# A change to a kernel

A Trainium2 kernel in Tile for eight cores. Each change is traced through the code before it is run; then its result is given, and at the end why.

## The inputs

From the reference program:

~~~python
kernel_name = 'mk_macaron_d1_jaxref_r8_4d0f70'
~~~

The reference program's inputs, by name, type and shape, before any split over the cores:

~~~text
L0_attn_x: bfloat16 [16, 512, 128]
L0_attn_norm_w: bfloat16 [4, 128]
L0_attn_Win: bfloat16 [4, 128, 512]
L0_attn_conv_w: bfloat16 [4, 256, 4]
L0_attn_conv_b: bfloat16 [4, 256]
L0_attn_Wx: bfloat16 [4, 256, 96]
L0_attn_Wdt: bfloat16 [4, 64, 256]
L0_attn_bdt: bfloat16 [4, 256]
L0_attn_A_log: bfloat16 [4, 256, 16]
L0_attn_Dp: bfloat16 [4, 256]
L0_attn_Wblk: bfloat16 [4, 256, 128]
L0_attn_Wout: bfloat16 [128, 128]
L0_attn_bout: bfloat16 [128]
L0_ffn_Ws: bfloat16 [128, 8]
L0_ffn_bs: bfloat16 [8]
L0_ffn_Wg: bfloat16 [8, 128, 344]
L0_ffn_Wu: bfloat16 [8, 128, 344]
L0_ffn_Wd: bfloat16 [8, 344, 128]
~~~

## The kernel

This version passes the check below.

~~~python
import concourse.bass as bass
from concourse import mybir
F32 = mybir.dt.float32
BF = mybir.dt.bfloat16
U32 = mybir.dt.uint32
AF = mybir.ActivationFunctionType
ALU = mybir.AluOpType
ENG = mybir.EngineType
NL = 4
NS = 16
T = 512
SEQ = 2
FCH = [(0, 128), (128, 128), (256, 88)]
NE = 8
EPS = 1e-5
def input_shard_spec():
    return {"L0_attn_x": (("core_a", "core_b", "hbm"), None, None)}
def kernel(tc, ins, outs):
    nc = tc.nc
    out = outs[0]
    I = {k[3:]: v for k, v in ins.items()}
    from contextlib import ExitStack
    with ExitStack() as st:
        cst = st.enter_context(tc.sbuf_pool(name="cst", bufs=1))
        wk = st.enter_context(tc.sbuf_pool(name="wk", bufs=2))
        ps = st.enter_context(tc.psum_pool(name="ps", bufs=1))
        dr = st.enter_context(tc.tile_pool(name="dr", bufs=2, space=bass.MemoryType.DRAM))
        V, S, G, P = nc.vector, nc.scalar, nc.gpsimd, nc.tensor
        def m_tile(name, shape=(128, T), dt=F32):
            return ps.tile(list(shape), dt, name=name, tag="m", bufs=3)
        def db_tile(name, shape=(128, T), dt=F32):
            return ps.tile(list(shape), dt, name=name, tag="db", bufs=3)
        def y_tile(name, shape=(128, T), dt=F32):
            return ps.tile(list(shape), dt, name=name, tag="y", bufs=2)
        xin = cst.tile([128, SEQ, 4, 128], BF, name="xin")
        x_v = I["attn_x"][:, :, :].rearrange("s (p t) d -> s p t d", p=128)
        for s in range(SEQ):
            nc.sync.dma_start(out=xin[:, s], in_=x_v[s])
        Ws = cst.tile([128, NE], BF, name="Ws")
        nc.sync.dma_start(out=Ws[:], in_=I["ffn_Ws"][:, :])
        bsb = cst.tile([128, NE], BF, name="bsb")
        nc.sync.dma_start(out=bsb[:], in_=I["ffn_bs"][:][None, :].to_broadcast([128, NE]))
        Wg = cst.tile([128, NE, 344], BF, name="Wg")
        Wu = cst.tile([128, NE, 344], BF, name="Wu")
        Wd = cst.tile([128, NE, 3, 128], BF, name="Wd")
        wg_v = I["ffn_Wg"][:, :, :].rearrange("e d f -> d e f")
        wu_v = I["ffn_Wu"][:, :, :].rearrange("e d f -> d e f")
        for h in range(4):
            nc.sync.dma_start(out=Wg[:, 2 * h:2 * h + 2], in_=wg_v[:, 2 * h:2 * h + 2])
            nc.sync.dma_start(out=Wu[:, 2 * h:2 * h + 2], in_=wu_v[:, 2 * h:2 * h + 2])
        nc.sync.dma_start(out=Wd[:, :, 0], in_=I["ffn_Wd"][:, 0:128, :].rearrange("e f d -> f e d"))
        nc.sync.dma_start(out=Wd[:, :, 1], in_=I["ffn_Wd"][:, 128:256, :].rearrange("e f d -> f e d"))
        nc.sync.dma_start(out=Wd[0:88, :, 2], in_=I["ffn_Wd"][:, 256:344, :].rearrange("e f d -> f e d"))
        Win = cst.tile([128, NL, 512], BF, name="Win")
        nc.sync.dma_start(out=Win[:], in_=I["attn_Win"][:, :, :].rearrange("l d f -> d l f"))
        vecs = cst.tile([32, 128], BF, name="vecs")
        V.memset(vecs[:], 0.0)
        nc.sync.dma_start(out=vecs[0:4], in_=I["attn_norm_w"][:, :])
        nc.sync.dma_start(out=vecs[4:12], in_=I["attn_conv_b"][:, :].rearrange("l (c p) -> (l c) p", p=128))
        nc.sync.dma_start(out=vecs[12:20], in_=I["attn_Dp"][:, :].rearrange("l (c p) -> (l c) p", p=128))
        nc.sync.dma_start(out=vecs[20:21], in_=I["attn_bout"][:][None, :])
        cw = wk.tile([128, NL, 256, 4], BF, name="cw", tag="D")
        nc.sync.dma_start(out=cw[:], in_=I["attn_conv_w"][:, :, :].rearrange("l c k -> (l c k)")[None, :].to_broadcast([128, NL * 1024]).rearrange("p (l c k) -> p l c k", l=NL, k=4))
        Wx = cst.tile([128, NL, 2, 96], BF, name="Wx")
        nc.sync.dma_start(out=Wx[:], in_=I["attn_Wx"][:, :, :].rearrange("l (c p) f -> p l c f", p=128))
        Wdt = cst.tile([128, NL, 256], BF, name="Wdt")
        V.memset(Wdt[:], 0.0)
        nc.sync.dma_start(out=Wdt[0:64], in_=I["attn_Wdt"][:, :, :].rearrange("l r f -> r l f"))
        nc.sync.dma_start(out=Wdt[96:97], in_=I["attn_bdt"][:, :][None, :, :])
        Alog = cst.tile([128, NL, 2, NS], BF, name="Alog")
        nc.sync.dma_start(out=Alog[:], in_=I["attn_A_log"][:, :, :].rearrange("l (c p) n -> p l c n", p=128))
        Wb = cst.tile([128, NL, 2, 128], BF, name="Wb")
        nc.sync.dma_start(out=Wb[:], in_=I["attn_Wblk"][:, :, :].rearrange("l (c p) f -> p l c f", p=128))
        Wo = cst.tile([128, 128], BF, name="Wo")
        nc.sync.dma_start(out=Wo[:], in_=I["attn_Wout"][:, :])
        onesf = cst.tile([128, 128], F32, name="onesf")
        V.memset(onesf[:], 1.0)
        idf = cst.tile([128, 128], F32, name="idf")
        G.affine_select(idf[:], onesf[:], pattern=[[1, 128]], compare_op=ALU.is_equal, fill=0.0, base=0, channel_multiplier=-1)
        idb = cst.tile([128, 128], BF, name="idb")
        V.tensor_copy(idb[:], idf[:])
        cen = cst.tile([128, 128], F32, name="cen")
        V.tensor_scalar(cen[:], idf[:], -1.0 / 128, None, ALU.add)
        avg = cst.tile([128, 128], BF, name="avg")
        V.memset(avg[:], 1.0 / 128)
        eps = cst.tile([128, 1], F32, name="eps")
        V.memset(eps[:], EPS)
        one1 = cst.tile([128, 1], F32, name="one1")
        V.memset(one1[:], 1.0)
        iot = cst.tile([128, NE], F32, name="iot")
        G.iota(iot[:], pattern=[[1, NE]], base=0, channel_multiplier=0, allow_small_or_imprecise_dtypes=True)
        xd = []
        for s in range(SEQ):
            t = cst.tile([128, T], BF, name=f"xd{s}")
            V.memset(t[:], 0.0)
            V.memset(t[96:97, :], 1.0)
            xd.append(t)
        xnp = []
        for s in range(SEQ):
            t = cst.tile([128, 4 + T], BF, name=f"xnp{s}")
            V.memset(t[:, 0:4], 0.0)
            xnp.append(t)
        hres = [cst.tile([128, T], F32, name=f"h{s}") for s in range(SEQ)]
        x0 = [cst.tile([128, T], F32, name=f"x0{s}") for s in range(SEQ)]
        x1 = [cst.tile([128, T], F32, name=f"x1{s}") for s in range(SEQ)]
        x2 = x0
        mine = [cst.tile([128, 4, 128], BF, name=f"mine{s}") for s in range(SEQ)]
        st.enter_context(tc.manual_schedule(engines={ENG.PE, ENG.Activation, ENG.DVE, ENG.Pool}))
        def perm(ap):
            return ap.rearrange("d (t p) -> d t p", t=4)
        def nat(ap):
            return ap.rearrange("d (p t) -> d t p", t=4)
        def load_x(s):
            pt = m_tile("pt", (128, 4, 128), BF)
            for t in range(4):
                P.transpose(pt[:, t, :], xin[:, s, t, :], idb[:])
            S.activation(x0[s][:], pt[:].rearrange("d t p -> d (t p)"), AF.Copy)
        def layernorm(src, dst, view):
            cp = db_tile("cp")
            P.matmul(cp[:], cen[:], src[:], start=True, stop=True)
            sq = wk.tile([128, T], BF, name="sq")
            S.activation(sq[:], cp[:], AF.Square)
            vp = m_tile("vp")
            P.matmul(vp[:], avg[:], sq[:], start=True, stop=True)
            rs = wk.tile([128, T], F32, name="rs")
            S.activation(rs[:], vp[:], AF.Ln, bias=eps[:])
            S.activation(rs[:], rs[:], AF.Exp, scale=-0.5)
            if view is None:
                V.tensor_tensor(dst, cp[:], rs[:], ALU.mult)
            else:
                V.tensor_tensor(dst, view(cp[:]), view(rs[:]), ALU.mult)
        def router(xn):
            lp = m_tile("lp", (128, 4, NE))
            for t in range(4):
                P.matmul(lp[:, t, :], xn[:, t * 128:t * 128 + 128], Ws[:], start=True, stop=True)
            lg = wk.tile([128, 4, NE], F32, name="lg")
            V.tensor_tensor(lg[:], lp[:], bsb[:, None, :].to_broadcast([128, 4, NE]), ALU.add)
            mx = wk.tile([128, 4, 8], F32, name="mx")
            ix = wk.tile([128, 4, 8], U32, name="ix")
            for t in range(4):
                V.max(mx[:, t, :], lg[:, t, :])
                V.max_index(ix[:, t, :], mx[:, t, :], lg[:, t, :])
            ixf = wk.tile([128, 4, 2], F32, name="ixf")
            V.tensor_copy(ixf[:], ix[:, :, 0:2])
            dd = wk.tile([128, 4], F32, name="dd")
            V.tensor_tensor(dd[:], mx[:, :, 0], mx[:, :, 1], ALU.subtract)
            th = wk.tile([128, 4], F32, name="th")
            S.activation(th[:], dd[:], AF.Tanh, scale=0.5)
            pr = wk.tile([128, 2, 4], F32, name="pr")
            V.tensor_scalar(pr[:, 0, :], th[:], 0.25, 0.25, ALU.mult, ALU.add)
            V.tensor_scalar(pr[:, 1, :], th[:], -0.25, 0.25, ALU.mult, ALU.add)
            c0 = wk.tile([128, 4, NE], F32, name="c0")
            c1 = wk.tile([128, 4, NE], F32, name="c1")
            cb = wk.tile([128, 4, NE], BF, name="cb")
            io = iot[:, None, :].to_broadcast([128, 4, NE])
            for k, c in ((0, c0), (1, c1)):
                V.tensor_tensor(c[:], io, ixf[:, :, k:k + 1].to_broadcast([128, 4, NE]), ALU.is_equal)
                V.tensor_tensor(c[:], c[:], pr[:, k, :, None].to_broadcast([128, 4, NE]), ALU.mult)
            V.tensor_tensor(cb[:], c0[:], c1[:], ALU.add)
            return cb
        def ffn(xn, cb):
            acc = y_tile("acc")
            work = [(e, c) for e in range(NE) for c in range(3)]
            xs = {}
            sg = {}
            up = {}
            hT = {}
            def scale_x(e):
                cp = m_tile("cbp")
                for t in range(4):
                    P.matmul(cp[:, t * 128:t * 128 + 128], cb[:, t, e:e + 1].to_broadcast([128, 128]), idb[:], start=True, stop=True)
                xs[e] = wk.tile([128, T], BF, name="xs", bufs=3)
                V.tensor_tensor(xs[e][:], xn[:], cp[:], ALU.mult)
            def gate(i):
                e, c = work[i]
                f0, fw = FCH[c]
                gp = m_tile("gp")
                P.matmul(gp[0:fw], Wg[:, e, f0:f0 + fw], xn[:], start=True, stop=True)
                sg[i] = wk.tile([128, T], BF, name="sg", bufs=4)
                S.activation(sg[i][0:fw], gp[0:fw], AF.Silu)
                up[i] = db_tile("up")
                P.matmul(up[i][0:fw], Wu[:, e, f0:f0 + fw], xs[e][:], start=True, stop=True)
            def mul(i):
                e, c = work[i]
                f0, fw = FCH[c]
                hT[i] = wk.tile([128, T], BF, name="hT", bufs=5)
                V.tensor_tensor(hT[i][0:fw], sg[i][0:fw], up[i][0:fw], ALU.mult)
            def down(i):
                e, c = work[i]
                f0, fw = FCH[c]
                P.matmul(acc[:], Wd[0:fw, e, c, :], hT[i][0:fw], start=(i == 0), stop=(i == len(work) - 1))
            scale_x(0)
            for i in range(len(work) + 3):
                if i < len(work):
                    if i % 3 == 0 and work[i][0] + 1 < NE:
                        scale_x(work[i][0] + 1)
                    gate(i)
                if 1 <= i < len(work) + 1:
                    mul(i - 1)
                if i >= 3:
                    down(i - 3)
            return acc
        xn1 = [cst.tile([128, T], BF, name=f"xn1{s}") for s in range(SEQ)]
        for s in range(SEQ):
            load_x(s)
        for s in range(SEQ):
            layernorm(x0[s], xn1[s][:], None)
        vp = db_tile("vecp", (128, 32), BF)
        P.transpose(vp[:], vecs[:], idb[0:32, 0:32])
        vec = cst.tile([128, 32], F32, name="vec")
        V.tensor_copy(vec[:], vp[:])
        A = cst.tile([128, NL, 2, NS], F32, name="A")
        S.activation(A[:], Alog[:], AF.Exp)
        G.tensor_scalar(A[:], A[:], -1.0, None, ALU.mult)
        Wn = Win
        Wc = cst.tile([128, NL, 4, 256], BF, name="Wc")
        for l in range(NL):
            G.tensor_tensor(Wn[:, l, :], Win[:, l, :], vec[:, l:l + 1].to_broadcast([128, 512]), ALU.mult)
            for k in range(4):
                G.tensor_tensor(Wc[:, l, k, :], Wn[:, l, 0:256], cw[:, l, :, k], ALU.mult)
        dD = cst.tile([128, NL * 2, 128], BF, name="dD")
        G.affine_select(dD[:], vec[:, 12:20, None].to_broadcast([128, 8, 128]), pattern=[[0, 8], [1, 128]], compare_op=ALU.is_equal, fill=0.0, base=0, channel_multiplier=-1)
        cbs = [router(xn1[s]) for s in range(SEQ)]
        for s in range(SEQ):
            acc = ffn(xn1[s], cbs[s])
            V.tensor_tensor(x1[s][:], x0[s][:], acc[:], ALU.add)
        for s in range(SEQ):
            layernorm(x1[s], nat(hres[s][:]), perm)
        class Job:
            pass
        def pre(s, l):
            j = Job()
            j.s, j.l = s, l
            h = hres[s]
            sq = wk.tile([128, T], BF, name="sq")
            S.activation(sq[:], h[:], AF.Square)
            yield j
            vp = m_tile("vp")
            P.matmul(vp[:], avg[:], sq[:], start=True, stop=True)
            rs = wk.tile([128, T], F32, name="rs")
            S.activation(rs[:], vp[:], AF.Ln, bias=eps[:])
            S.activation(rs[:], rs[:], AF.Exp, scale=-0.5)
            yield j
            xn = xnp[s]
            V.tensor_tensor(xn[:, 4:], h[:], rs[:], ALU.mult)
            yield j
            j.xc = wk.tile([128, 2, T], BF, name="xc")
            j.zs = wk.tile([128, 2, T], BF, name="zs")
            cps = []
            for c in range(2):
                cp = m_tile("cvp")
                for k in range(4):
                    P.matmul(cp[:], Wc[:, l, k, c * 128:c * 128 + 128], xn[:, 1 + k:1 + k + T], start=(k == 0), stop=(k == 3))
                cps.append(cp)
            zp0 = m_tile("zp")
            P.matmul(zp0[:], Wn[:, l, 256:384], xn[:, 4:], start=True, stop=True)
            yield j
            for c in range(2):
                S.activation(j.xc[:, c, :], cps[c][:], AF.Silu, bias=vec[:, 4 + l * 2 + c:5 + l * 2 + c])
            S.activation(j.zs[:, 0, :], zp0[:], AF.Silu)
            zp1 = m_tile("zp")
            P.matmul(zp1[:], Wn[:, l, 384:512], xn[:, 4:], start=True, stop=True)
            S.activation(j.zs[:, 1, :], zp1[:], AF.Silu)
            yield j
            xp = m_tile("xp")
            for c in range(2):
                P.matmul(xp[0:64], Wx[:, l, c, 0:64], j.xc[:, c, :], start=(c == 0), stop=(c == 1))
            cp = m_tile("cp2")
            for c in range(2):
                P.matmul(cp[0:16], Wx[:, l, c, 80:96], j.xc[:, c, :], start=(c == 0), stop=(c == 1))
            bp = m_tile("bp", (128, 4, NS))
            for t in range(4):
                for c in range(2):
                    P.matmul(bp[:, t, :], j.xc[:, c, t * 128:t * 128 + 128], Wx[:, l, c, 64:80], start=(c == 0), stop=(c == 1))
            S.activation(xd[s][0:64], xp[0:64], AF.Copy)
            Csb = wk.tile([16, T], BF, name="Csb")
            S.activation(Csb[:], cp[0:16], AF.Copy)
            Bt = wk.tile([128, 4, NS], BF, name="Bt")
            S.activation(Bt[:], bp[:], AF.Copy)
            yield j
            cd = dr.tile([NS, T], BF, name="cd")
            nc.sync.dma_start(out=cd[:], in_=Csb[:])
            j.C = wk.tile([128, NS, T], BF, name="Cbc")
            nc.sync.dma_start(out=j.C[:], in_=cd[:].rearrange("n t -> (n t)")[None, :].to_broadcast([128, NS * T]).rearrange("p (n t) -> p n t", n=NS))
            dps = []
            for c in range(2):
                dp = m_tile("dp")
                P.matmul(dp[:], Wdt[0:97, l, c * 128:c * 128 + 128], xd[s][0:97], start=True, stop=True)
                dps.append(dp)
            yield j
            vm = wk.tile([128, 2, T], F32, name="vm", bufs=1)
            for c in range(2):
                V.tensor_scalar(vm[:, c, :], dps[c][:], 40.0, None, ALU.min)
            yield j
            S.activation(vm[:], vm[:], AF.Exp)
            S.activation(vm[:], vm[:], AF.Ln, bias=one1[:])
            yield j
            j.dl = wk.tile([128, 2, T], BF, name="dl")
            for c in range(2):
                V.tensor_tensor(j.dl[:, c, :], dps[c][:], vm[:, c, :], ALU.max)
            du = wk.tile([128, 2, T], BF, name="du")
            V.tensor_tensor(du[:], j.dl[:], j.xc[:], ALU.mult)
            yield j
            j.duT = wk.tile([128, 4, 256], BF, name="duT")
            tp = m_tile("tp", (128, 4, 256), BF)
            for t in range(4):
                for c in range(2):
                    P.transpose(tp[:, t, c * 128:c * 128 + 128], du[:, c, t * 128:t * 128 + 128], idb[:])
            yield j
            S.activation(j.duT[:], tp[:], AF.Copy)
            j.D = wk.tile([128, 4, NS, 128], BF, name="D")
            for t in range(4):
                G.affine_select(j.D[:, t], Bt[:, t, :, None].to_broadcast([128, NS, 128]), pattern=[[0, NS], [1, 128]], compare_op=ALU.is_equal, fill=0.0, base=0, channel_multiplier=-1)
                yield j
        def main(j, side, every_n, on_dve):
            s, l = j.s, j.l
            items = [(c, n) for c in range(2) for n in range(NS)]
            N = len(items)
            da, db, hh, hc = {}, {}, {}, {}
            yp = {}
            LA, LAG = 2, 4
            j.yz = wk.tile([128, 2, T], BF, name="yz")
            def prep(i):
                c, n = items[i]
                db[i] = db_tile("db")
                for t in range(4):
                    P.matmul(db[i][:, t * 128:t * 128 + 128], j.duT[:, t, c * 128:c * 128 + 128], j.D[:, t, n, :], start=True, stop=True)
                da[i] = wk.tile([128, T], BF, name="da", bufs=4)
                S.activation(da[i][:], j.dl[:, c, :], AF.Exp, scale=A[:, l, c, n:n + 1])
            def scan(i):
                c, n = items[i]
                hh[i] = wk.tile([128, T], BF, name="hh", bufs=5)
                V.tensor_tensor_scan(hh[i][:], da[i][:], db[i][:], 0.0, ALU.mult, ALU.add)
                hc[i] = wk.tile([128, T], BF, name="hc", bufs=6)
            def cmul(i):
                c, n = items[i]
                eng = V if on_dve(i) else G
                eng.tensor_tensor(hc[i][:], hh[i][:], j.C[:, n, :], ALU.mult)
            def acc(i):
                c, n = items[i]
                if n == 0:
                    yp[c] = y_tile("yp")
                    P.matmul(yp[c][:], dD[:, l * 2 + c, :], j.xc[:, c, :], start=True, stop=False)
                P.matmul(yp[c][:], idb[:], hc[i][:], start=False, stop=(n == NS - 1))
            def fin(c):
                V.tensor_tensor(j.yz[:, c, :], yp[c][:], j.zs[:, c, :], ALU.mult)
            prep(0)
            prep(1)
            for i in range(N + LAG):
                if i + LA < N:
                    prep(i + LA)
                if i < N:
                    scan(i)
                    if not on_dve(i):
                        cmul(i)
                if 1 <= i <= N and on_dve(i - 1):
                    cmul(i - 1)
                if i >= LAG:
                    acc(i - LAG)
                if i == NS + LAG + 1:
                    fin(0)
                if i < N:
                    for _ in range(every_n):
                        next(side, None)
            fin(1)
        def post(j):
            s, l = j.s, j.l
            op = m_tile("op")
            for c in range(2):
                P.matmul(op[:], Wb[:, l, c, :], j.yz[:, c, :], start=(c == 0), stop=(c == 1))
            yield
            V.tensor_tensor(hres[s][:], hres[s][:], op[:], ALU.add)
            yield
        jobs = {}
        def side(s, l, prev):
            if prev is not None:
                yield from post(prev)
            if l < NL:
                for j in pre(s, l):
                    jobs[s, l] = j
                    yield
        for _ in side(0, 0, None):
            pass
        order = [(s, l) for l in range(NL) for s in range(SEQ)]
        on_dve = lambda i: i % 5 == 4
        for k, (s, l) in enumerate(order):
            prev = jobs[order[k - 1]] if k > 0 else None
            nx = order[k + 1] if k + 1 < len(order) else None
            sd = side(nx[0], nx[1], prev) if nx else side(0, NL, prev)
            main(jobs[s, l], sd, 1, on_dve)
            for _ in sd:
                pass
        for _ in post(jobs[1, NL - 1]):
            pass
        xn2 = xn1
        for s in range(SEQ):
            hb = wk.tile([128, T], BF, name="hb", bufs=1)
            V.tensor_copy(hb[:], hres[s][:])
            op = m_tile("op")
            P.matmul(op[:], Wo[:], hb[:], start=True, stop=True)
            V.scalar_tensor_tensor(perm(x2[s][:]), nat(op[:]), vec[:, 20:21], perm(x1[s][:]), ALU.add, ALU.add)
        for s in range(SEQ):
            layernorm(x2[s], xn2[s][:], None)
        cbs = [router(xn2[s]) for s in range(SEQ)]
        out_v = out[:, :, :].rearrange("(r s) (p t) d -> s p r (t d)", s=SEQ, p=128)
        for s in range(SEQ):
            acc = ffn(xn2[s], cbs[s])
            x3 = wk.tile([128, T], F32, name="x3", bufs=1)
            V.tensor_tensor(x3[:], x2[s][:], acc[:], ALU.add)
            fp = m_tile("fp", (128, 4, 128))
            for t in range(4):
                P.transpose(fp[:, t, :], x3[:, t * 128:t * 128 + 128], idf[:])
            V.tensor_copy(mine[s][:], fp[:])
            ev = wk.tile([128, 8, 512], BF, name="ev", tag="Cbc")
            with tc.collective(replica_groups=[list(range(8))], shared_outs=[ev[:]], sems=1) as cc:
                (recv,) = cc.sems
                cc.remote_dma_broadcast_einops(ev[:], mine[s][:].rearrange("p t d -> p (t d)"), remote_sem=recv, repeat="R p f -> S p R f")
                cc.wait_inc(recv, 16, acquire=[ev[:]])
            nc.sync.dma_start(out=out_v[s], in_=ev[:])
~~~

## The check

Each version is built for the chip and then run in the instruction-level simulator with its race detector on. The run must end, and the outputs must be finite and agree with the reference within bounds. A version can fail by a data race, a semaphore race, a deadlock, NaN or inf, wrong values, a read of memory that it has not written, or a refusal by the build. The simulator fills memory that was never written with NaN and refuses most reads of bytes that still belong to an earlier tile. Tile gives a tile its slot at its first write; tiles of one tag take their slots in the order in which the code first writes them, while other ready work may be reordered; a deadlock over slots is found when the kernel is built.

## Change 1, to the kernel above

~~~diff
--- before.py
+++ after.py
@@ -123,6 +123,7 @@
             vp = m_tile("vp")
             P.matmul(vp[:], avg[:], sq[:], start=True, stop=True)
             rs = wk.tile([128, T], F32, name="rs")
+            S.preload_act_table_set("natural_log_exp_and_others")
             S.activation(rs[:], vp[:], AF.Ln, bias=eps[:])
             S.activation(rs[:], rs[:], AF.Exp, scale=-0.5)
             if view is None:
@@ -238,6 +239,7 @@
             vp = m_tile("vp")
             P.matmul(vp[:], avg[:], sq[:], start=True, stop=True)
             rs = wk.tile([128, T], F32, name="rs")
+            S.preload_act_table_set("natural_log_exp_and_others")
             S.activation(rs[:], vp[:], AF.Ln, bias=eps[:])
             S.activation(rs[:], rs[:], AF.Exp, scale=-0.5)
             yield j
@@ -292,6 +294,7 @@
             for c in range(2):
                 V.tensor_scalar(vm[:, c, :], dps[c][:], 40.0, None, ALU.min)
             yield j
+            S.preload_act_table_set("natural_log_exp_and_others")
             S.activation(vm[:], vm[:], AF.Exp)
             S.activation(vm[:], vm[:], AF.Ln, bias=one1[:])
             yield j
@@ -318,20 +321,22 @@
             N = len(items)
             da, db, hh, hc = {}, {}, {}, {}
             yp = {}
-            LA, LAG = 2, 4
+            LP, LE, LAG = 2, 8, 8
             j.yz = wk.tile([128, 2, T], BF, name="yz")
             def prep(i):
                 c, n = items[i]
                 db[i] = db_tile("db")
                 for t in range(4):
                     P.matmul(db[i][:, t * 128:t * 128 + 128], j.duT[:, t, c * 128:c * 128 + 128], j.D[:, t, n, :], start=True, stop=True)
-                da[i] = wk.tile([128, T], BF, name="da", bufs=4)
+            def expo(i):
+                c, n = items[i]
+                da[i] = wk.tile([128, T], BF, name="da", bufs=10)
                 S.activation(da[i][:], j.dl[:, c, :], AF.Exp, scale=A[:, l, c, n:n + 1])
             def scan(i):
                 c, n = items[i]
-                hh[i] = wk.tile([128, T], BF, name="hh", bufs=5)
+                hh[i] = wk.tile([128, T], BF, name="hh", bufs=8)
                 V.tensor_tensor_scan(hh[i][:], da[i][:], db[i][:], 0.0, ALU.mult, ALU.add)
-                hc[i] = wk.tile([128, T], BF, name="hc", bufs=6)
+                hc[i] = wk.tile([128, T], BF, name="hc", bufs=10)
             def cmul(i):
                 c, n = items[i]
                 eng = V if on_dve(i) else G
@@ -344,11 +349,15 @@
                 P.matmul(yp[c][:], idb[:], hc[i][:], start=False, stop=(n == NS - 1))
             def fin(c):
                 V.tensor_tensor(j.yz[:, c, :], yp[c][:], j.zs[:, c, :], ALU.mult)
-            prep(0)
-            prep(1)
+            for i in range(LP):
+                prep(i)
+            for i in range(LE):
+                expo(i)
             for i in range(N + LAG):
-                if i + LA < N:
-                    prep(i + LA)
+                if i + LP < N:
+                    prep(i + LP)
+                if i + LE < N:
+                    expo(i + LE)
                 if i < N:
                     scan(i)
                     if not on_dve(i):
~~~

### Trace

1. Hunks in order.
 - Hunk 1 adds `S.preload_act_table_set("natural_log_exp_and_others")` to `layernorm`, before its Ln and Exp.
 - Hunk 2 adds the same line to `pre`, before the Ln and Exp on `rs`.
 - Hunk 3 adds it before the Exp and Ln on `vm`.
 - Hunk 4 replaces `LA, LAG = 2, 4` by `LP, LE, LAG = 2, 8, 8`, splits `expo` out of `prep`, and sets tags `da` 4→10, `hh` 5→8, `hc` 6→10.
 - Hunk 5 changes the prologue to two `prep` and eight `expo`, and adds `expo(i + LE)` to the trip.

2. Preload lines. Each stands directly before the pair it serves, for example `S.preload_act_table_set(...)`, then `S.activation(rs[:], vp[:], AF.Ln, bias=eps[:])`, then the Exp. ACT is in the `manual_schedule` set, so these stay adjacent. The call has no tensor operand, so it adds no slot and no data edge. Could the set lack a function? The Trainium skill's ScalarE page says `natural_log_exp_and_others` holds both exp and ln. Could a later Silu, Tanh or Square then run against the wrong set, which that page warns gives smooth wrong results? The same page says a back-end pass puts a load before every activation that needs one. The closing facts are the set's contents and that pass. Whether the builder accepts the name as a string is not shown by the printed lines.

3. Space. `da` grows by 6 × 1024, `hh` by 3 × 1024, `hc` by 4 × 1024: 13312 bytes per partition, with no matching shrink. The total, padded to 32 bytes:
 - `cst` weights: xin 2048, Ws 32, bsb 32, Wg 5504, Wu 5504, Wd 6144, Win 4096, vecs 256, Wx 1536, Wdt 2048, Alog 256, Wb 2048, Wo 256 = 29760.
 - `cst` constants: onesf 512, idf 512, idb 256, cen 512, avg 256, eps 32, one1 32, iot 32 = 2144.
 - `cst` state: xd 2048, xnp 2 × 1056 = 2112, h 4096, x0 4096, x1 4096, mine 2048, xn1 2048, vec 128, A 512, Wc 8192, dD 2048 = 31424. `x2` and `Wn` are aliases. `cst` is 63328.
 - `wk` large: tag D 2 × 16384 = 32768 (cw shares it), tag Cbc 32768 (ev shares it) = 65536.
 - `wk` FFN and norms: sq 2048, rs 4096, xs 3072, sg 4096, hT 5120 = 18432.
 - `wk` router: lg, mx, ix, c0, c1 at 256 each, ixf 64, dd 64, th 64, pr 64, cb 128 = 1664.
 - `wk` job: xc, zs, dl, du, duT, yz at 4096 each = 24576; Csb 2048, Bt 256, vm 4096 = 30976.
 - `wk` main: da 10240, hh 8192, hc 10240 = 28672. hb 1024 and x3 2048 = 3072.
 - `wk` is 148352. The sum is 211680.
 The limit on the Trainium skill's SBUF page is 224 KiB minus 16 KiB of descriptor scratch, about 208 KiB. The rest is about 1,200 bytes. It fits on the printed tiles, but narrowly; a further hidden reservation above about 1,200 bytes would refuse it.

4. `da`, ten slots. The prologue writes da[0]..da[7]. Trip 0 writes da[8], trip 1 da[9]. Trip 2 writes da[10], which needs da[0] released; `scan(0)` read it in trip 0. Trip 15 writes da[23] and needs da[13], read in trip 13. Trip 23 writes da[31], needing da[21], scanned in trip 21. `if i + LE < N` stops there. The next job's prologue needs tiles 22..29 of this job, all scanned by trip 29. Every needed reader stands earlier in the code, so no slot cycle arises.

5. `db`, three banks. `prep(i+2)` needs db[i-1], read by `scan(i - 1)` one trip earlier. Does separating Exp from the matmuls leave a scan without input? In trip i `scan(i)` reads da[i], written in trip i-8 or the prologue, and db[i], written in trip i-2 or the prologue. Both precede it.

6. `hh`, eight slots. hh[8] in trip 8 needs hh[0], read by `cmul(0)` in trip 0. The late readers are the DVE products: hh[4] is read in trip 5, while hh[12] is written in trip 12. hh[29] is read by `cmul(29)` in trip 30. Closed.

7. `hc`, ten slots, filled at `cmul`. Are the first writes out of index order harmful? `on_dve` is true for 4, 9, 14, 19, 24, 29. In trip 5 Pool writes hc[5] and then DVE writes hc[4], so positions 4 and 5 swap. Position 10 is hc[9], also swapped with hc[10], both in trip 10; `acc(0)` and `acc(1)` stood in trips 8 and 9. Position 14 is hc[15] in trip 15, and needs hc[0]..hc[4] released, the last of them read by `acc(4)` in trip 12. Position 15 is hc[14], which needs hc[5] released too, read by `acc(5)` in trip 13. At most hc[i-8]..hc[i] live in a trip: nine, under ten. With the old six slots LAG 8 would have blocked; ten closes it. The last, `acc(31)`, is in trip 39, and `range(N + LAG)` is 40 trips.

8. `acc` and `fin`. `acc(0)` in trip 8 starts yp[0]; `acc(15)` in trip 23 ends it; `acc(16)` in trip 24 opens yp[1] in the second `y` bank. `if i == NS + LAG + 1` is trip 25, so fin(0) follows the stop, and `fin(1)` follows trip 39. In the next job yp[0] takes the slot that fin(0) freed. The groups are in different banks, so the start flag of yp[1] clears no bits of yp[0].

9. Cross-engine order. Can ACT, now eight ahead, close a cycle with the side work? ACT in trip i issues `expo(i+8)`, waiting on scan(i-2), then side activations waiting on PE or DVE work traced earlier. PE waits on scan(i-1), hc[i-8], and earlier side tiles. All waits point backward in the code, so the four ordered queues always advance.

10. Job tiles. `j.dl` is read by the early Exp; `for _ in sd: pass` completes pre(k+1), including `dl`, `duT` and `D`, before main(k+1). `xc`, now read until trip 24, has two slots; the third allocation comes in main(k+1). `yz` is read by post(k) in main(k+1), and its slot recurs in main(k+2). `next(side, None)` still runs 32 times against fewer than 20 yields.

11. Weighing. No order, slot or value fault is found; the arithmetic per element is unchanged. The riskiest new access is hc[14] into the slot of hc[5], closed by `acc(i - LAG)` in trip 13. What remains is the build: about 1,200 bytes of margin and the preload call's acceptance. The forecast is a pass, with a build refusal as the main alternative.

Verdict before the run: it passes the check (chance of passing: 82 in 100).

### Result

The version passed the check.

## Why change 1 passed

A near version deadlocked:

~~~text
concourse.bass_interp.DeadlockException: Deadlock detected!
Tile db_1218 (needed by I-1219, InstMatmult from kernel.py::330) is waiting for a slot of tag 'db' (without tag= or offset=, a tile's tag is its name) of pool 'ps' (bufs=3); all of that tag's slots are held by db_1164, db_1180, db_1203.
Tile hc_1173 (needed by I-1191, InstTensorTensor from kernel.py::343) is waiting for a slot of tag 'hc' (without tag= or offset=, a tile's tag is its name) of pool 'wk' (bufs=6); all of that tag's slots are held by hc_1075, hc_1091, hc_1123, hc_1142, hc_1156, hc_1189.
[cut]
~~~

From that version to this one:

~~~diff
--- before.py
+++ after.py
@@ -335,7 +335,7 @@
             def scan(i):
                 c, n = items[i]
-                hh[i] = wk.tile([128, T], BF, name="hh", bufs=10)
+                hh[i] = wk.tile([128, T], BF, name="hh", bufs=8)
                 V.tensor_tensor_scan(hh[i][:], da[i][:], db[i][:], 0.0, ALU.mult, ALU.add)
-                hc[i] = wk.tile([128, T], BF, name="hc", bufs=6)
+                hc[i] = wk.tile([128, T], BF, name="hc", bufs=10)
             def cmul(i):
                 c, n = items[i]
~~~

The place most easily broken is the `hc` tag, because `LAG` rises from 4 to 8. An `hc` tile is read by `acc(i - LAG)`, now eight trips after its scan. `name="hc", bufs=10` keeps this right.

The near version had `bufs=6`. Counting the tiles and instructions of each trip gives 16 ids for trip 9 and 23 for trip 10, the distances from db_1164 to db_1180 and on to db_1203. So hc_1173 is hc[9], which DVE writes in trip 10 (I-1191), and the tiles holding the slots are hc[4] to hc[8] and hc[10]. The next one released is hc[4], by `acc(4)` on PE in trip 12. That stands behind `prep(14)` in the same trip (I-1219, db_1218). `prep(14)` needs the bank of db[11], freed by `scan(11)`, which stands on DVE behind I-1191. The cycle is closed.

With ten slots hc[9] is the eleventh first write and needs only hc[0], read by `acc(0)` in trip 8. Later DVE products repeat this: hc[14], in trip 15, needs hc[5], read in trip 13. A Pool product's slot reader also comes earlier, as with hc[15], which needs hc[4], read in trip 12.

The rule follows from the check's text and the message: a first write waits until a slot of its tag is free. `hh` at 8 suffices, since hh[i] is read by trip i+1 and reused in trip i+8.

On a chip. No chip run of this version is shown, and a pass in the simulator leaves that open.

The trace in hindsight. The forecast was right. Step 7 decided it: it placed the swapped first writes, matched each reused slot to its `acc`, and said six slots with LAG 8 would block, which the near run confirms. It did not trace the cycle itself, through `db` and the DVE queue.

Step 3's total of 211680 bytes recounts; with `hh` still at 10 and `hc` at 10 it would be 213728, above the limit of about 208 KiB (not run). The result settles two open doubts: step 2's, whether the builder accepts the preload call, and step 3's, whether the margin of about 1,200 bytes is enough.

To carry over. When a change lengthens the lag between a tile's first write and its last reader, recount that tag's slots in first-write order, and follow each slot's release through the other engines' queues, here DVE to PE to `db` and back to DVE.
